# Two-slot buffer for the cumulative-decay rows, with the row loads issued one pair earlier

A Trainium2 kernel in raw Bass, reviewed for correctness before it was run.

## The reference

~~~python
import numpy as np
import jax
import jax.numpy as jnp
def _softmax(x, axis=-1):
    return jax.nn.softmax(x, axis=axis)
def _gelu(x):
    return jax.nn.gelu(x, approximate=True)
def _silu(x):
    return jax.nn.silu(x)
def _sigmoid(x):
    return jax.nn.sigmoid(x)
def _layernorm(x, axis=-1, eps=1e-05):
    m = jnp.mean(x, axis=axis, keepdims=True)
    v = jnp.var(x, axis=axis, keepdims=True)
    return (x - m) / jnp.sqrt(v + eps)
def _scatter_add(tgt, idx, src, axis=0):
    return tgt.at[idx].add(src)
def _segment_sum(src, seg, n):
    return jax.ops.segment_sum(src, seg, n)
kernel_name = 'mk_decoder_preln_d1_seqx_r8_2d7449'
def setup_inputs(seed: int=0):
    np.random.seed(seed)
    _w = jnp.asarray
    def _rec_inputs():
        import jax
        import jax.numpy as jnp
        _rk = jax.random.key(seed)
        x = -0.000125 + 0.9999 * jax.random.normal(jax.random.fold_in(_rk, 1), (2, 256, 512), jnp.float32)
        _lenS = 256 - jax.random.randint(jax.random.fold_in(_rk, 7), (2,), 0, max(1, 256 // 4) + 1, jnp.int32)
        _lenS2 = 512 - jax.random.randint(jax.random.fold_in(_rk, 8), (2,), 0, max(1, 512 // 4) + 1, jnp.int32)
        _ctx_4096P = jax.random.normal(jax.random.fold_in(_rk, 11), (2, 16, 512), jnp.float32)
        _ctx_4096c = jax.random.dirichlet(jax.random.fold_in(_rk, 511), 0.3 * jnp.ones((16,), jnp.float32), (2, 512))
        _ctx_4096t = jnp.einsum('bsk,bkd->bsd', _ctx_4096c, _ctx_4096P)
        _ctx_4096t = _ctx_4096t * jax.lax.rsqrt(jnp.mean(jnp.square(_ctx_4096t)) + 1e-12) * 0.953939
        ctx_4096 = -5.72187e-05 + 0.999849 * (_ctx_4096t + 0.3 * jax.random.normal(jax.random.fold_in(_rk, 611), (2, 512, 512), jnp.float32))
        return (x, ctx_4096)
    x, ctx_4096 = _rec_inputs()
    def _L0_attn_setup():
        import jax, jax.numpy as jnp
        import numpy as np
        H_M, P_M, G_M, N_M, K_CONV, CHUNK = (128, 64, 8, 128, 4, 128)
        D_MODEL = 512
        D_INNER = H_M * P_M
        CONV_DIM = D_INNER + 2 * G_M * N_M
        PROJ_DIM = D_INNER + CONV_DIM + H_M
        EPS = 1e-05
        def segsum(x):
            l = x.shape[-1]
            xe = jnp.broadcast_to(x[..., None], x.shape + (l,))
            m1 = jnp.tril(jnp.ones((l, l), dtype=bool), -1)
            s = jnp.cumsum(jnp.where(m1, xe, 0.0), axis=-2)
            m2 = jnp.tril(jnp.ones((l, l), dtype=bool), 0)
            return jnp.where(m2, s, -jnp.inf)
        def causal_conv(x, w, bconv):
            k = w.shape[1]
            s = x.shape[1]
            xp = jnp.pad(x, ((0, 0), (k - 1, 0), (0, 0)))
            y = sum((xp[:, i:i + s, :] * w[:, i] for i in range(k)))
            return y + bconv
        key = jax.random.key(seed)
        ks = jax.random.split(key, 8)
        B_, S = (1, 256)
        sc = 0.02
        return {'x': jax.random.normal(ks[0], (B_, S, D_MODEL), dtype=jnp.float32), 'norm_w': jnp.ones((D_MODEL,), dtype=jnp.float32), 'in_proj_w': jax.random.normal(ks[1], (PROJ_DIM, D_MODEL), dtype=jnp.float32) * sc, 'conv_w': jax.random.normal(ks[2], (CONV_DIM, K_CONV), dtype=jnp.float32) * 0.2, 'conv_b': jnp.zeros((CONV_DIM,), dtype=jnp.float32), 'dt_bias': jax.random.uniform(ks[3], (H_M,), dtype=jnp.float32) * 0.1, 'A_log': jnp.log(1.0 + 15.0 * jax.random.uniform(ks[4], (H_M,), dtype=jnp.float32)), 'Dp': jnp.ones((H_M,), dtype=jnp.float32), 'gnorm_w': jnp.ones((D_INNER,), dtype=jnp.float32), 'out_proj_w': jax.random.normal(ks[5], (D_MODEL, D_INNER), dtype=jnp.float32) * sc}
    _L0_attn_all = _L0_attn_setup()
    _L0_attn_in = {k: v for k, v in _L0_attn_all.items() if k in ('norm_w', 'in_proj_w', 'conv_w', 'conv_b', 'dt_bias', 'A_log', 'Dp', 'gnorm_w', 'out_proj_w')}
    del _L0_attn_all
    def _L0_xattn_setup():
        import jax, jax.numpy as jnp
        import numpy as np
        QMIN = 0.0
        QMAX = 255.0
        def fake_quant(x, scale, zp):
            s = scale.reshape(())
            z = zp.reshape(())
            q = jnp.clip(jnp.round(x / s + z), QMIN, QMAX)
            return (q - z) * s
        key = jax.random.key(seed)
        k1, k2 = jax.random.split(key)
        B, M, K, N = (4, 256, 512, 512)
        x1 = jax.random.normal(k1, (B, M, K), dtype=jnp.float32)
        x2 = jax.random.normal(k2, (B, K, N), dtype=jnp.float32)
        x1_scale = jnp.full((1,), 8.0 / 255.0, dtype=jnp.float32)
        x1_zp = jnp.full((1,), 128.0, dtype=jnp.float32)
        x2_scale = jnp.full((1,), 8.0 / 255.0, dtype=jnp.float32)
        x2_zp = jnp.full((1,), 128.0, dtype=jnp.float32)
        return {'x1': x1, 'x2': x2, 'x1_scale': x1_scale, 'x1_zp': x1_zp, 'x2_scale': x2_scale, 'x2_zp': x2_zp}
    _L0_xattn_all = _L0_xattn_setup()
    _L0_xattn_in = {k: v for k, v in _L0_xattn_all.items() if k in ('x1_scale', 'x1_zp', 'x2_scale', 'x2_zp')}
    del _L0_xattn_all
    def _L0_ffn_setup():
        import jax, jax.numpy as jnp
        import numpy as np
        NUM_EXPERTS = 4
        HIDDEN = 512
        RANK = 8
        ALPHA = 8.0
        SCALE = ALPHA / RANK
        key = jax.random.key(seed)
        ks = jax.random.split(key, 6)
        B, T, H, E, R = (4, 512, HIDDEN, NUM_EXPERTS, RANK)
        x = jax.random.normal(ks[0], (B, T, H), dtype=jnp.float32)
        W_up = jax.random.normal(ks[1], (H, H), dtype=jnp.float32) / np.sqrt(H)
        gate_w = jax.random.normal(ks[2], (E, H), dtype=jnp.float32) / np.sqrt(H)
        expert_bias = jnp.zeros((E,), dtype=jnp.float32)
        lora_A = jax.random.normal(ks[3], (E, R, H), dtype=jnp.float32) / np.sqrt(H)
        lora_B = jax.random.normal(ks[4], (E, H, R), dtype=jnp.float32) * 0.01
        return {'x': x, 'W_up': W_up, 'gate_w': gate_w, 'expert_bias': expert_bias, 'lora_A': lora_A, 'lora_B': lora_B}
    _L0_ffn_all = _L0_ffn_setup()
    _L0_ffn_in = {k: v for k, v in _L0_ffn_all.items() if k in ('W_up', 'gate_w', 'expert_bias', 'lora_A', 'lora_B')}
    del _L0_ffn_all
    return {'x': x, 'ctx_4096': ctx_4096, 'L0_attn_norm_w': _L0_attn_in['norm_w'], 'L0_attn_in_proj_w': _L0_attn_in['in_proj_w'], 'L0_attn_conv_w': _L0_attn_in['conv_w'], 'L0_attn_conv_b': _L0_attn_in['conv_b'], 'L0_attn_dt_bias': _L0_attn_in['dt_bias'], 'L0_attn_A_log': _L0_attn_in['A_log'], 'L0_attn_Dp': _L0_attn_in['Dp'], 'L0_attn_gnorm_w': _L0_attn_in['gnorm_w'], 'L0_attn_out_proj_w': _L0_attn_in['out_proj_w'], 'L0_xattn_x1_scale': _L0_xattn_in['x1_scale'], 'L0_xattn_x1_zp': _L0_xattn_in['x1_zp'], 'L0_xattn_x2_scale': _L0_xattn_in['x2_scale'], 'L0_xattn_x2_zp': _L0_xattn_in['x2_zp'], 'L0_ffn_W_up': _L0_ffn_in['W_up'], 'L0_ffn_gate_w': _L0_ffn_in['gate_w'], 'L0_ffn_expert_bias': _L0_ffn_in['expert_bias'], 'L0_ffn_lora_A': _L0_ffn_in['lora_A'], 'L0_ffn_lora_B': _L0_ffn_in['lora_B']}
def reference(x, ctx_4096, L0_attn_norm_w, L0_attn_in_proj_w, L0_attn_conv_w, L0_attn_conv_b, L0_attn_dt_bias, L0_attn_A_log, L0_attn_Dp, L0_attn_gnorm_w, L0_attn_out_proj_w, L0_xattn_x1_scale, L0_xattn_x1_zp, L0_xattn_x2_scale, L0_xattn_x2_zp, L0_ffn_W_up, L0_ffn_gate_w, L0_ffn_expert_bias, L0_ffn_lora_A, L0_ffn_lora_B):
    import jax
    import jax.numpy as jnp
    def _L0_attn_ref(x, norm_w, in_proj_w, conv_w, conv_b, dt_bias, A_log, Dp, gnorm_w, out_proj_w):
        import jax, jax.numpy as jnp
        import numpy as np
        H_M, P_M, G_M, N_M, K_CONV, CHUNK = (128, 64, 8, 128, 4, 128)
        D_MODEL = 512
        D_INNER = H_M * P_M
        CONV_DIM = D_INNER + 2 * G_M * N_M
        PROJ_DIM = D_INNER + CONV_DIM + H_M
        EPS = 1e-05
        def segsum(x):
            l = x.shape[-1]
            xe = jnp.broadcast_to(x[..., None], x.shape + (l,))
            m1 = jnp.tril(jnp.ones((l, l), dtype=bool), -1)
            s = jnp.cumsum(jnp.where(m1, xe, 0.0), axis=-2)
            m2 = jnp.tril(jnp.ones((l, l), dtype=bool), 0)
            return jnp.where(m2, s, -jnp.inf)
        def causal_conv(x, w, bconv):
            k = w.shape[1]
            s = x.shape[1]
            xp = jnp.pad(x, ((0, 0), (k - 1, 0), (0, 0)))
            y = sum((xp[:, i:i + s, :] * w[:, i] for i in range(k)))
            return y + bconv
        b, s, _ = x.shape
        residual = x
        h = x * jax.lax.rsqrt(jnp.mean(x * x, axis=-1, keepdims=True) + EPS) * norm_w
        proj = jnp.einsum('bsd,od->bso', h, in_proj_w)
        gate = proj[..., :D_INNER]
        hBC = proj[..., D_INNER:D_INNER + CONV_DIM]
        dt = proj[..., D_INNER + CONV_DIM:]
        hBC = jax.nn.silu(causal_conv(hBC, conv_w, conv_b))
        hid = hBC[..., :D_INNER].reshape(b, s, H_M, P_M)
        B = hBC[..., D_INNER:D_INNER + G_M * N_M].reshape(b, s, G_M, N_M)
        C = hBC[..., D_INNER + G_M * N_M:].reshape(b, s, G_M, N_M)
        dt = jax.nn.softplus(dt + dt_bias)
        A = -jnp.exp(A_log)
        pad = -s % CHUNK
        D_res = Dp[None, None, :, None] * hid
        hid_dt = hid * dt[..., None]
        A_full = A[None, None, :] * dt
        def padseq(t):
            return jnp.pad(t, [(0, 0), (0, pad)] + [(0, 0)] * (t.ndim - 2))
        hid_dt, A_full, Bp, Cp = (padseq(hid_dt), padseq(A_full), padseq(B), padseq(C))
        S = s + pad
        c, l = (S // CHUNK, CHUNK)
        hc = hid_dt.reshape(b, c, l, H_M, P_M)
        Ac = A_full.reshape(b, c, l, H_M).transpose(0, 3, 1, 2)
        rep = H_M // G_M
        Bh = jnp.repeat(Bp.reshape(b, c, l, G_M, N_M), rep, axis=3)
        Ch = jnp.repeat(Cp.reshape(b, c, l, G_M, N_M), rep, axis=3)
        A_cs = jnp.cumsum(Ac, axis=-1)
        L = jnp.exp(segsum(Ac))
        M = jnp.einsum('bcihn,bcjhn->bcijh', Ch, Bh) * jnp.transpose(L, (0, 2, 3, 4, 1))
        Y_diag = jnp.einsum('bcijh,bcjhp->bcihp', M, hc)
        decay_states = jnp.exp(A_cs[..., -1:] - A_cs)
        states = jnp.einsum('bclhn,bhcl,bclhp->bchpn', Bh, decay_states, hc)
        A_last = jnp.pad(A_cs[..., -1], ((0, 0), (0, 0), (1, 0)))
        decay_chunk = jnp.exp(segsum(A_last))
        states_cat = jnp.concatenate([jnp.zeros_like(states[:, :1]), states], axis=1)
        prev_states = jnp.einsum('bhij,bjhpn->bihpn', decay_chunk, states_cat)[:, :-1]
        Y_off = jnp.einsum('bclhn,bchpn,bhcl->bclhp', Ch, prev_states, jnp.exp(A_cs))
        y = (Y_diag + Y_off).reshape(b, S, H_M, P_M)[:, :s] + D_res
        y = y.reshape(b, s, D_INNER)
        yg = y * jax.nn.silu(gate)
        gsz = D_INNER // G_M
        ygr = yg.reshape(b, s, G_M, gsz)
        ygr = ygr * jax.lax.rsqrt(jnp.mean(ygr * ygr, axis=-1, keepdims=True) + EPS)
        y = ygr.reshape(b, s, D_INNER) * gnorm_w
        out = jnp.einsum('bsd,od->bso', y, out_proj_w)
        return residual + out
    def _L0_xattn_ref(x1, x2, x1_scale, x1_zp, x2_scale, x2_zp):
        import jax, jax.numpy as jnp
        import numpy as np
        QMIN = 0.0
        QMAX = 255.0
        def fake_quant(x, scale, zp):
            s = scale.reshape(())
            z = zp.reshape(())
            q = jnp.clip(jnp.round(x / s + z), QMIN, QMAX)
            return (q - z) * s
        q1 = fake_quant(x1, x1_scale, x1_zp)
        q2 = fake_quant(x2, x2_scale, x2_zp)
        return jnp.matmul(q1, q2)
    def _L0_ffn_ref(x, W_up, gate_w, expert_bias, lora_A, lora_B):
        import jax, jax.numpy as jnp
        import numpy as np
        NUM_EXPERTS = 4
        HIDDEN = 512
        RANK = 8
        ALPHA = 8.0
        SCALE = ALPHA / RANK
        B, T, H = x.shape
        E = gate_w.shape[0]
        x_flat = x.reshape(-1, H)
        logits = x_flat @ gate_w.T + expert_bias
        top1 = jnp.argmax(logits, axis=-1)
        one_hot = jax.nn.one_hot(top1, E, dtype=x_flat.dtype)
        base_out = jnp.einsum('bth,oh->bto', x, W_up)
        z = jnp.einsum('nh,erh->ner', x_flat, lora_A)
        d = jnp.einsum('ner,ehr->neh', z, lora_B) * SCALE
        delta = jnp.einsum('neh,ne->nh', d, one_hot)
        return base_out + delta.reshape(B, T, H)
    x = x + _L0_attn_ref(_layernorm(x, axis=-1), L0_attn_norm_w, L0_attn_in_proj_w, L0_attn_conv_w, L0_attn_conv_b, L0_attn_dt_bias, L0_attn_A_log, L0_attn_Dp, L0_attn_gnorm_w, L0_attn_out_proj_w)
    x = x + _L0_xattn_ref(_layernorm(x, axis=-1), ctx_4096, L0_xattn_x1_scale, L0_xattn_x1_zp, L0_xattn_x2_scale, L0_xattn_x2_zp)
    x = x + _L0_ffn_ref(_layernorm(x, axis=-1), L0_ffn_W_up, L0_ffn_gate_w, L0_ffn_expert_bias, L0_ffn_lora_A, L0_ffn_lora_B)
    return x
_drawn_inputs = setup_inputs
def setup_inputs(seed=0):
    import zlib
    import numpy as np
    out = dict(_drawn_inputs(seed))
    spreads = {'L0_attn_norm_w': (1.0, 0.2),
     'L0_attn_conv_b': (0.0, 0.1),
     'L0_attn_Dp': (1.0, 0.2),
     'L0_attn_gnorm_w': (1.0, 0.2),
     'L0_ffn_expert_bias': (0.0, 0.8)}
    factors = {'L0_attn_dt_bias': 8.0,
     'L0_attn_A_log': 4.63,
     'L0_ffn_gate_w': 8.0,
     'L0_ffn_lora_A': 8.0,
     'L0_ffn_lora_B': 8.0}
    for name, (base, spread) in spreads.items():
        noise = np.random.default_rng([zlib.crc32(name.encode()), seed]).standard_normal(out[name].shape)
        drawn = base * np.exp(spread * noise) if base else spread * noise
        out[name] = jnp.asarray(drawn.astype(out[name].dtype))
    for name, factor in factors.items():
        out[name] = (out[name] * factor).astype(out[name].dtype)
    return out
~~~

## The kernel before

This version passed the check below.

Parts that the change does not touch are left out, as marked.

~~~python
from contextlib import ExitStack
import numpy as np
import concourse.bass as bass
from concourse import mybir
P = 128
D_MODEL = 512
KT = D_MODEL // P
TOK = 512
BLK = TOK // P
SEQS, SEQ = 2, 256
GROUPS = 8
PAIRS = 8
HEADS = 16
HD = 64
TILES = 2 * PAIRS + 2
CONVS = PAIRS + 2
WRING = 3
LEAD = 2
RING = 4
HALF = PAIRS // 2
TAPS = 4
PAD_TILES = 4
ROW = 32
EPS = 1e-5
MASKED = -1e30
EXPERTS, RANK = 4, 8
LORA = EXPERTS * RANK
ROUND = float(2 ** 23)
MID = 128.0
# ... lines 30 to 32 left out
ACT = mybir.ActivationFunctionType
ALU = mybir.AluOpType
AX_X = mybir.AxisListType.X
CREDIT = 2
O_CREDIT = 2 * BLK
A_CREDIT = BLK
def decoder_program(nc, x, w_in, conv_tab, d_tab, gn_tab, nw_tab, dtb_tab, alog_tab, w_out, ctx_in,
# ... lines 40 to 43 left out
    with ExitStack() as stack:
        def sem(name):
            return stack.enter_context(nc.semaphore(name))
# ... lines 47 to 59 left out
        acc = put("acc", [P, BLK, D_MODEL], F32)
        ident = put("ident", [P, P], F32)
        ident_bf = put("ident_bf", [P, P], BF16)
        mask_bf = put("mask_bf", [P, BLK, P], BF16)
        ones_f = put("ones_f", [P, 2], F32)
        half_f = put("half_f", [P, BLK], F32)
        ones_r = put("ones_r", [ROW + 2, P], F32R)
        conv_all = put("conv_all", [P, GROUPS, CONVS, TAPS + 1], F32)
        d_all = put("d_all", [P, GROUPS, PAIRS], F32)
        gn_all = put("gn_all", [P, GROUPS, PAIRS], F32)
        cst = put("cst", [P, 8], F32)
        nacs_all = put("nacs_all", [P, BLK, P], F32)
        dt_all = put("dt_all", [P, BLK, P], F32)
        dtd_all = put("dtd_all", [P, SEQS, P], F32)
        conv_g = put("conv_g", [P, CONVS, TAPS + 1], F32)
        d_g = put("d_g", [P, PAIRS], F32)
        gn_g = put("gn_g", [P, PAIRS], F32)
        nacs_g = put("nacs_g", [P, BLK, HEADS], F32)
        dt_g = put("dt_g", [P, BLK, HEADS], F32)
        dtd_g = put("dtd_g", [P, SEQS, HEADS], F32)
        ss_g = put("ss_g", [P, BLK], F32)
        rstd_g = put("rstd_g", [P, BLK], F32)
        stats = put("stats", [P, BLK, 6], F32)
        mv = put("mv", [P, BLK, 2], F32)
        var_e = put("var_e", [P, BLK], F32)
        rstd_t = put("rstd_t", [P, BLK], F32)
        hid = put("hid", [P, RING, TOK], F32)
        gate = put("gate", [P, RING, TOK], F32)
        b_t = put("b_t", [P, TOK], F32)
        c_t = put("c_t", [P, TOK], F32)
        c_cur = put("c_cur", [P, SEQS, P], F32)
        b_tok = put("b_tok", [P, SEQS, P], F32)
        cb = put("cb", [P, BLK, P], F32)
        rows = put("rows", [ROW + 2, TOK], F32R)
        decay = put("decay", [P, 2, 2, TOK], F32)
        eacs = put("eacs", [P, 2, 2, SEQS, P], F32)
        c_dec = put("c_dec", [P, 2, 2, SEQS, P], F32)
        hc = put("hc", [P, 2, BLK, P], F32)
        hcd = put("hcd", [P, 2, SEQS, P], F32)
        prev = put("prev", [P, 2, SEQS, P], F32)
        y1 = put("y1", [P, TOK], F32)
        yg = put("yg", [P, 2, TOK], F32)
        ysq = put("ysq", [P, 2, TOK], F32)
        ysum = put("ysum", [P, TOK], F32)
        o_part = put("o_part", [P, BLK, D_MODEL], F32)
        cacc = put("cacc", [P, 2, SEQS, SEQ], F32)
        th = put("th", [P, 2, TOK], F32)
        thg = put("thg", [P, TOK], F32)
        wo_raw = put("wo_raw", [P, 2, D_MODEL], F32)
        h_hi = put("h_hi", [P, KT, TOK], F32R)
        h_lo = put("h_lo", [P, KT, TOK], F32R)
        w_raw = put("w_raw", [P, WRING, D_MODEL], F32)
        w_hi = put("w_hi", [P, WRING, D_MODEL], F32R)
        w_lo = put("w_lo", [P, WRING, D_MODEL], F32R)
        y_hi = put("y_hi", [P, PAIRS, TOK], F32R)
        y_lo = put("y_lo", [P, PAIRS, TOK], F32R)
        wo_hi = put("wo_hi", [P, PAIRS, D_MODEL], F32R)
        wo_lo = put("wo_lo", [P, PAIRS, D_MODEL], F32R)
        assert top[0] <= nc.sbuf_usable_end, (top[0], nc.sbuf_usable_end)
        at = [place["y_hi"]]
        xt = put("xt", [P, BLK, D_MODEL], F32, at)
        hs = put("hs", [P, BLK, D_MODEL], F32, at)
        wdt_raw = put("wdt_raw", [P, D_MODEL], F32, at)
        wdt_hi = put("wdt_hi", [P, D_MODEL], F32R, at)
        wdt_lo = put("wdt_lo", [P, D_MODEL], F32R, at)
        dtx = put("dtx", [P, TOK], F32, at)
        ex = put("ex", [P, TOK], F32, at)
# ... lines 127 to 149 left out
        inv = put("inv", [P, 2], F32, at)
        shift = put("shift", [P, 2], F32, at)
        s12 = put("s12", [P, 4], F32, at)
        rsum = put("rsum", [P, BLK], F32, at)
        assert at[0] <= place["y_hi"]
        at = [place["hid"]]
        n_t = put("n_t", [P, BLK, D_MODEL], F32, at)
        n_tt = put("n_tt", [P, KT, TOK], F32, at)
        assert at[0] <= place["b_t"]
        at = [place["decay"]]
        lvl1 = put("lvl1", [P, BLK, D_MODEL], BF16, at)
        lvl1_t = put("lvl1_t", [P, KT, TOK], BF16, at)
        col = put("col", [P, SEQS, D_MODEL], F32, at)
        lb = put("lb", [LORA, D_MODEL], F32, at)
        zm_t = put("zm_t", [LORA, BLK, P], F32, at)
        zl = put("zl", [P, BLK, LORA + EXPERTS], F32, at)
        lmax = put("lmax", [P, BLK], F32, at)
        hit = put("hit", [P, BLK, EXPERTS], F32, at)
        none_yet = put("none_yet", [P, BLK, EXPERTS], F32, at)
        zm = put("zm", [P, BLK, LORA], F32, at)
        assert at[0] <= place["y1"]
        ps_p = [stack.enter_context(nc.psum_tensor(f"ps_p{i}", [P, TOK], F32)) for i in range(2)]
        ps_a = stack.enter_context(nc.psum_tensor("ps_a", [P, 2, TOK], F32))
        ps_t = stack.enter_context(nc.psum_tensor("ps_t", [P, TOK], F32))
        ps_y = stack.enter_context(nc.psum_tensor("ps_y", [P, TOK], F32))
        ps_o = stack.enter_context(nc.psum_tensor("ps_o", [P, TOK], F32))
        ps_x = stack.enter_context(nc.psum_tensor("ps_x", [P, TOK], F32))
        x_in = [sem(f"x_in{b}") for b in range(BLK)]
        tabs_in = sem("tabs_in")
        wdt_in = sem("wdt_in")
        w_in_s = [sem(f"w_in{i}") for i in range(WRING)]
        wo_in_s = [sem(f"wo_in{i}") for i in range(2)]
        rows_out = sem("rows_out")
        rows_in = sem("rows_in")
        ctx_in = [sem(f"ctx_in{s}") for s in range(SEQS)]
        ffn_in = sem("ffn_in")
        stored = sem("stored")
        pool_pre = sem("pool_pre")
        vec_pre = sem("vec_pre")
        act_pre = sem("act_pre")
        pe_pre = sem("pe_pre")
        w_hi_made = sem("w_hi_made")
        w_lo_made = sem("w_lo_made")
        proj_made = sem("proj_made")
        tapped = sem("tapped")
        conved = sem("conved")
        conv_tanh = sem("conv_tanh")
        silu_made = sem("silu_made")
        gate_tanh = sem("gate_tanh")
        gate_made = sem("gate_made")
        conv_tab_set = sem("conv_tab_set")
        out_tab_set = sem("out_tab_set")
        head_tabs = sem("head_tabs")
        hid_turned = sem("hid_turned")
        acs_spread = sem("acs_spread")
        acs_masked = sem("acs_masked")
        e_made = sem("e_made")
        l_made = sem("l_made")
        hc_made = sem("hc_made")
        hcd_made = sem("hcd_made")
        m_made = sem("m_made")
        c_copied = sem("c_copied")
        cdec_made = sem("cdec_made")
        state_made = sem("state_made")
        prev_made = sem("prev_made")
        y_made = sem("y_made")
        y1_made = sem("y1_made")
# ... lines 217 to 254 left out
        out_made = sem("out_made")
        def past(eng, s, count):
            if isinstance(count, int) and count < 1:
                return
            eng.wait_ge(s, count)
        def following(g, u, by):
            return (g + (u + by) // PAIRS, (u + by) % PAIRS)
        def exists(last, u, by):
            return not last or u + by < PAIRS
        def run_steps(eng, step):
            for u in range(HALF):
                step(0, u, False, u)
            with eng.Fori(0, GROUPS - 1) as g:
                for u in range(HALF, PAIRS):
                    step(g, u, False, None)
                for u in range(HALF):
                    step(g + 1, u, False, None)
            for u in range(HALF, PAIRS):
                step(GROUPS - 1, u, True, None)
        def projects(u, last, first):
            return exists(last, u, LEAD) and (first is None or u + LEAD >= RING)
        def hid_tile(u):
            return 2 + 2 * u
        def gate_tile(u):
            return 3 + 2 * u
        def conv_of(t):
            return t if t < 2 else 1 + t // 2
        def free_slot(g, u):
            return O_CREDIT + 2 * BLK * g - (BLK if u < HALF else 0)
        def turn_bank(k):
            return ps_t if k % 2 == 0 else ps_y
        def turn_bank_bf(k):
            return turn_bank(k)[:, 0:TOK // 2].bitcast(BF16)
        last_group = GROUPS - 1
        block = stack.enter_context(nc.Block())
        @block.sync
        def _(sp):
            def load_w(p, t):
                past(sp, w_lo_made, TILES * p + t - WRING + 1)
                sp.dma_start(w_raw[:, t % WRING, :],
                             w_in[bass.ds(TILES * p + t, 1)].rearrange("o p d -> p (o d)")
                             ).then_inc(w_in_s[t % WRING], 16)
            def load_wo(g, u):
                past(sp, wo_lo_made, CREDIT + PAIRS * g + u - 1)
                sp.dma_start(wo_raw[:, u % 2, :],
                             w_out[bass.ds(PAIRS * g + u, 1)].rearrange("o p d -> p (o d)")
                             ).then_inc(wo_in_s[u % 2], 16)
            def load_rows(g, u):
                past(sp, acs_spread, PAIRS * g + u)
                for h in range(2):
                    sp.dma_start(rows[ROW * h:ROW * h + 2, :].bitcast(F32),
                                 acs_rows[:, bass.ds(PAIRS * g + u, 1), h].rearrange("s o t -> s (o t)")
                                 ).then_inc(rows_in, 16)
            for b in range(BLK):
                sp.dma_start(xt[:, b], x_blocks[:, b]).then_inc(x_in[b], 16)
            sp.dma_start(wdt_raw[:], w_in[TILES * GROUPS]).then_inc(wdt_in, 16)
            for dst, src in ((nw, nw_tab), (dtb, dtb_tab), (alog, alog_tab), (conv_all, conv_tab)):
                sp.dma_start(dst[:], src).then_inc(tabs_in, 16)
            for t in range(WRING):
                load_w(0, t)
            for dst, src in ((d_all, d_tab), (gn_all, gn_tab)):
                sp.dma_start(dst[:], src).then_inc(tabs_in, 16)
            sp.dma_start(cst[:], consts.to_broadcast([P, 8])).then_inc(tabs_in, 16)
            load_w(0, 3)
            load_w(0, 4)
            sp.wait_ge(vec_pre, V_ACS_SPLIT)
            for i, part in enumerate((acs_hi, acs_lo)):
                sp.dma_start(acs_rows[i].rearrange("q h t -> (q h) t"), part[:].bitcast(F32)
                             ).then_inc(rows_out, 16)
            load_w(0, 5)
            load_w(0, 6)
            sp.wait_ge(rows_out, 32)
            load_rows(0, 0)
            for t in range(2, 2 + 2 * RING):
                load_w(0, t + 5)
            load_wo(0, 0)
            load_wo(0, 1)
            load_rows(0, 1)
            def step(g, u, last, first):
                if first != 0 and exists(last, u, 1):
                    load_rows(*following(g, u, 1))
                if projects(u, last, first):
                    load_w(*weights_ahead(g, u, 0))
                if exists(last, u, 2):
                    load_wo(*following(g, u, 2))
                if projects(u, last, first):
                    load_w(*weights_ahead(g, u, 1))
                    if u == 5 and not last or u == 6:
                        load_w(*weights_ahead(g, u, 2))
            def weights_ahead(g, u, i):
                p, v = following(g, u, LEAD)
                t = hid_tile(v) + i - (1 if u == 6 else 0)
                return p, t + 5
            run_steps(sp, step)
            sp.wait_ge(proj_made, TILES * GROUPS)
            sp.wait_ge(w_lo_made, TILES * GROUPS + 2)
            for s_w in range(WRING):
                sp.wait_ge(w_in_s[s_w], 16 * ((TILES * GROUPS + 4 - s_w) // WRING + 1))
            for b in range(SEQS):
                sp.dma_start(ctx_raw[:, b], ctx_tiles[:, b]).then_inc(ctx_in[b], 16)
            sp.dma_start(wup[:], w_up).then_inc(ffn_in, 16)
            sp.dma_start(wz[:], w_z).then_inc(ffn_in, 16)
            sp.wait_ge(y_made, CREDIT + PAIRS * GROUPS)
            sp.dma_start(lb[:], lora_b).then_inc(ffn_in, 16)
            for b in range(BLK):
                sp.wait_ge(out_made, b + 1)
                sp.dma_start(out_blocks[:, b], acc[:, b, :]).then_inc(stored, 16)
            sp.wait_ge(stored, 16 * BLK)
        @block.gpsimd
        def _(pool):
            nc.gpsimd.memset(half_f[:], -0.5).then_inc(pool_pre, 1)
            for i, ap in enumerate((ident, ident_bf, mask_bf)):
                nc.gpsimd.memset(ap[:], 0.0).then_inc(pool_pre, 1)
            nc.gpsimd.memset(ones_f[:], 1.0).then_inc(pool_pre, 1)
# ... lines 369 to 399 left out
            c_decayed(0, 0)
            def step(g, u, last, first):
                if exists(last, u, 1):
                    c_decayed(*following(g, u, 1))
                low_part(g, u)
                if u == 0 and first is None:
                    norm(g - 1)
            run_steps(pool, step)
# ... lines 408 to 414 left out
        def _(act):
# ... lines 416 to 421 left out
            def hi_part(p, t):
                act.wait_ge(w_in_s[t % WRING], 96 * p + 16 * (t // WRING + 1))
                past(act, proj_made, TILES * p + t - WRING + 1)
                nc.scalar.activation(w_hi[:, t % WRING, :], w_raw[:, t % WRING, :],
                                     ACT.Copy).then_inc(w_hi_made, 1)
# ... lines 427 to 436 left out
            def tap(p, t):
                i = conv_of(t)
                act.wait_ge(proj_made, TILES * p + t + 1)
                past(act, silu_made, CONVS * p + i - 1)
                nc.scalar.activation(cacc[:, i % 2].rearrange("c b t -> c (b t)"), ps_p[t % 2][:],
                                     ACT.Identity, bias=conv_g[:, i, TAPS:TAPS + 1],
# ... lines 443 to 448 left out
            def tanh_gate(p, u):
                act.wait_ge(proj_made, TILES * p + gate_tile(u) + 1)
                past(act, gate_made, PAIRS * p + u)
                nc.scalar.activation(thg[:], ps_p[1][:], ACT.Tanh, scale=0.5).then_inc(gate_tanh, 1)
            def exp_rows(g, u):
                act.wait_ge(acs_spread, PAIRS * g + u + 1)
                act.wait_ge(cdec_made, CREDIT + PAIRS * g + u - 1)
                nc.scalar.activation(
                    eacs[:, u % 2], ps_a[:].rearrange("n h (b c i) -> n h b c i", b=SEQS, c=2)[:, :, :, 1, :],
                    ACT.Exp).then_inc(e_made, 1)
            def exp_decay(g, u):
# ... lines 460 to 463 left out
                for h in range(2):
                    for b in range(BLK):
                        ins = nc.scalar.activation(
                            decay[:, u % 2, h, b * P:(b + 1) * P], ps_a[:, h, b * P:(b + 1) * P], ACT.Exp,
                            bias=nacs_g[:, b, 2 * u + h:2 * u + h + 1])
                ins.then_inc(l_made, 1)
# ... lines 470 to 487 left out
            def keep_bc(g):
                act.wait_ge(b_turned, g + 1)
                past(act, state_made, CREDIT + PAIRS * g)
                nc.scalar.copy(b_tok[:], ps_t[:, 0:2 * P].rearrange("n (b c) -> n b c", b=SEQS)
                               ).then_inc(btok_made, 1)
# ... lines 493 to 520 left out
            for u in range(1, RING):
# ... lines 522 to 527 left out
                tanh_gate(0, u)
            def step(g, u, last, first):
                near = exists(last, u, 1)
                ahead = projects(u, last, first)
                p, v = following(g, u, LEAD)
                nxt = following(g, u, 1)
                if u == 7 and near:
                    keep_bc(nxt[0])
                if near:
                    exp_rows(*nxt)
                    exp_decay(*nxt)
                high_and_square(g, u)
                if u == 6 and ahead:
                    hi_part(p, 3)
                    tap(p, 1)
                if ahead:
                    hi_part(p, hid_tile(v) + 2)
                    tap(p, hid_tile(v))
                    hi_part(p, hid_tile(v) + 3)
                if u == 6 and ahead:
                    tanh_conv(p, 1)
                if near:
# ... lines 550 to 557 left out
                if u == 4 or u == 7:
                    keep_half(g, 1 if u == 4 else 3)
                if u == 5 and not last:
                    hi_part(g + 1, 2)
                    act.wait_ge(conv_tab_set, g + 2)
# ... lines 563 to 570 left out
            for s in range(SEQS):
                for k in range(KT):
                    act.wait_ge(n_turned, KT * s + k + 1)
                    nc.scalar.copy(n_tt[:, k, 2 * s * P:2 * (s + 1) * P],
                                   turn_bank(k)[:, 0:2 * P]).then_inc(n_kept, 1)
        @block.tensor
        def _(pe):
            pe.sem_inc(y_made, CREDIT)
            pe.sem_inc(state_made, CREDIT)
            pe.sem_inc(o_made, O_CREDIT)
            pe.sem_inc(ss_summed, 1)
            def three(bank, stat_hi, stat_lo, mov_hi, mov_lo, first, last):
                nc.tensor.matmul(bank, stat_hi, mov_hi, start=first, stop=False)
                nc.tensor.matmul(bank, stat_lo, mov_hi, start=False, stop=False)
                return nc.tensor.matmul(bank, stat_hi, mov_lo, start=False, stop=last)
            pe.wait_ge(pool_pre, G_CONST)
            for k in range(KT):
                if k >= 2:
                    pe.wait_ge(vec_pre, V_HLO + k - 2)
                for b in range(BLK):
                    if k == 0:
                        pe.wait_ge(vec_pre, V_HS + b)
                    ins = nc.tensor.transpose(turn_bank(k)[:, b * P:(b + 1) * P],
                                              hs[:, b, k * P:(k + 1) * P], ident[:])
                ins.then_inc(pe_pre, 1)
# ... lines 596 to 598 left out
                ins = three(ps_x[:], wdt_hi[:, k * P:(k + 1) * P], wdt_lo[:, k * P:(k + 1) * P],
                            h_hi[:, k, :], h_lo[:, k, :], k == 0, k == KT - 1)
            ins.then_inc(pe_pre, 1)
            def project(p, t):
                pe.wait_ge(w_lo_made, TILES * p + t + 1)
                if t == 0:
                    past(pe, conved, 3 * CONVS * p)
                elif t == 1:
                    past(pe, gate_made, PAIRS * p)
                elif t == 2:
                    past(pe, conved, 3 * (CONVS * p + 1))
                elif t == 3:
                    past(pe, conved, 3 * (CONVS * p + 2))
                elif t % 2 == 0:
                    pe.wait_ge(conved, 3 * (CONVS * p + conv_of(t)))
                else:
                    pe.wait_ge(gate_made, PAIRS * p + t // 2 - 1)
                s = t % WRING
                for k in range(KT):
                    w = slice(k * P, (k + 1) * P)
                    ins = three(ps_p[t % 2][:], w_hi[:, s, w], w_lo[:, s, w], h_hi[:, k, :], h_lo[:, k, :],
                                k == 0, k == KT - 1)
                ins.then_inc(proj_made, 1)
            def turn_hid(g, u):
                past(pe, hcd_made, PAIRS * g + u)
                if u == 0:
                    pe.wait_ge(btok_made, g + 1)
                pe.wait_ge(silu_made, CONVS * g + 2 + u + 1)
                for b in range(BLK):
                    ins = nc.tensor.transpose(ps_t[:, b * P:(b + 1) * P],
                                              hid[:, u % RING, b * P:(b + 1) * P], ident[:])
                ins.then_inc(hid_turned, 1)
            def spread(g, u):
                pe.wait_ge(rows_in, 32 * PAIRS * g + 32 * (u + 1))
                past(pe, l_made, PAIRS * g + u)
                for h in range(2):
                    r = slice(ROW * h, ROW * h + 2)
                    ins = nc.tensor.matmul(ps_a[:, h, :], ones_r[r, :], rows[r, :], start=True, stop=True)
                ins.then_inc(acs_spread, 1)
            def add_mask(g, u):
                pe.wait_ge(e_made, PAIRS * g + u + 1)
                for h in range(2):
                    ins = nc.tensor.matmul(ps_a[:, h, :], ident_bf[:],
                                           mask_bf[:].rearrange("j b i -> j (b i)"),
                                           start=False, stop=True, skip_group_check=True)
                ins.then_inc(acs_masked, 1)
            def states(g, u):
                pe.wait_ge(hcd_made, PAIRS * g + u + 1)
                if u == 0:
                    pe.wait_ge(cb_kept, g + 1)
                    pe.wait_ge(btok_made, g + 1)
                else:
                    pe.wait_ge(prev_made, CREDIT + PAIRS * g + u)
                if u == 2:
                    past(pe, ss_kept, g)
                for b in range(SEQS):
                    ins = nc.tensor.matmul(ps_x[:, b * P:(b + 1) * P], b_tok[:, b, :],
                                           hcd[:, u % 2, b, :], start=True, stop=True)
                ins.then_inc(state_made, 1)
            def scan(g, u):
                pe.wait_ge(m_made, PAIRS * g + u + 1)
                pe.wait_ge(hc_made, PAIRS * g + u + 1)
                pe.wait_ge(prev_made, CREDIT + PAIRS * g + u + 1)
                pe.wait_ge(cdec_made, CREDIT + PAIRS * g + u + 1)
                past(pe, y1_made, PAIRS * g + u)
                r = u % 2
                for b in range(BLK):
                    for h in range(2):
                        ch = slice(h * HD, (h + 1) * HD)
                        dst = ps_y[ch, b * P:(b + 1) * P]
                        ins = nc.tensor.matmul(dst, hc[:, r, b, ch], decay[:, r, h, b * P:(b + 1) * P],
                                               start=True, stop=(b % 2 == 0))
                    if b % 2 == 1:
                        for h in range(2):
                            ch = slice(h * HD, (h + 1) * HD)
                            dst = ps_y[ch, b * P:(b + 1) * P]
                            ins = nc.tensor.matmul(dst, prev[:, r, b // 2, ch], c_dec[:, r, h, b // 2, :],
                                                   start=False, stop=True)
                ins.then_inc(y_made, 1)
            def group_products(g):
                pe.wait_ge(silu_made, CONVS * g + 2)
                past(pe, hcd_made, PAIRS * g)
                for b in range(SEQS):
                    ins = nc.tensor.transpose(ps_t[:, b * P:(b + 1) * P],
                                              b_t[:, 2 * b * P:(2 * b + 1) * P], ident[:])
                ins.then_inc(b_turned, 1)
                past(pe, prev_made, CREDIT + PAIRS * g)
                for b in range(BLK):
                    ins = nc.tensor.matmul(ps_x[:, b * P:(b + 1) * P], b_t[:, b * P:(b + 1) * P],
                                           c_t[:, b * P:(b + 1) * P], start=True, stop=True)
                ins.then_inc(cb_made, 1)
            def sum_squares(g):
                pe.wait_ge(ysum_made, CREDIT + PAIRS * g + PAIRS)
                if not (isinstance(g, int) and g == last_group):
                    pe.wait_ge(prev_made, CREDIT + PAIRS * g + PAIRS + 2)
                for b in range(BLK):
                    ins = nc.tensor.matmul(ps_x[:, b:b + 1], ysum[:, b * P:(b + 1) * P], ones_f[:, 0:1],
                                           start=True, stop=True)
                ins.then_inc(ss_summed, 1)
            def out_half(g, half, b):
                if b == 0:
                    pe.wait_ge(y_lo_made, CREDIT + PAIRS * g + HALF * (half + 1))
                    pe.wait_ge(wo_lo_made, CREDIT + PAIRS * g + HALF * (half + 1))
                if half == 0 and b == 0:
                    pe.wait_ge(o_added, A_CREDIT + 2 * BLK * g)
                elif half == 0 or b == 0:
# ... lines 705 to 707 left out
                t = slice(b * P, (b + 1) * P)
                for u in range(HALF * half, HALF * (half + 1)):
                    ins = three(ps_o[:], y_hi[:, u, t], y_lo[:, u, t], wo_hi[:, u, :], wo_lo[:, u, :],
                                u % HALF == 0, u % HALF == HALF - 1)
                ins.then_inc(o_made, 1)
            for t in range(4):
                project(0, t)
            pe.wait_ge(vec_pre, V_ACS)
            for b in range(BLK):
                ins = nc.tensor.transpose(ps_y[:, b * P:(b + 1) * P], acs_h[:, b * P:(b + 1) * P], ident[:])
            ins.then_inc(pe_pre, 1)
            for b in range(BLK):
                ins = nc.tensor.transpose(ps_t[:, b * P:(b + 1) * P], dt_h[:, b * P:(b + 1) * P], ident[:])
            ins.then_inc(pe_pre, 1)
            pe.wait_ge(vec_pre, V_DTD)
            for b in range(SEQS):
                ins = nc.tensor.transpose(ps_x[:, b * P:(b + 1) * P], dtd_h[:, b, :], ident[:])
            ins.then_inc(pe_pre, 1)
            pe.wait_ge(vec_pre, V_TOK)
# ... lines 727 to 732 left out
            for t in range(5, 2 + 2 * RING):
                project(0, t)
            def step(g, u, last, first):
                near = exists(last, u, 1)
                ahead = projects(u, last, first)
                p, v = following(g, u, LEAD)
                nxt = following(g, u, 1)
                if u == 7 and near:
                    group_products(nxt[0])
                    spread(*nxt)
# ... lines 743 to 746 left out
                if near:
                    add_mask(*nxt)
                if u == 7 and near:
                    turn_hid(*nxt)
                if u == 4 or u == 7:
                    out_half(g, 0, 0 if u == 4 else 2)
                if u == 6 and ahead:
                    project(p, 1)
                if ahead:
                    project(p, hid_tile(v))
                if near:
                    states(*nxt)
                if u == 0 and first is None:
                    sum_squares(g - 1)
                if u < HALF and first is None:
                    out_half(g - 1, 1, u)
                if ahead:
                    project(p, gate_tile(v))
                if u == 4 or u == 7:
                    out_half(g, 0, 1 if u == 4 else 3)
                if u == 5 and not last:
                    project(g + 1, 0)
            run_steps(pe, step)
            for s in range(SEQS):
                pe.wait_ge(lvl2_made, s + 1)
                for k in range(KT):
                    ins = nc.tensor.matmul(ps_p[s][:], ones_bf[:], lvl2[:, s, k, :], start=(k == 0),
                                           stop=(k == KT - 1))
                ins.then_inc(col_summed, 1)
# ... lines 776 to 778 left out
            for s in range(SEQS):
                for k in range(KT):
                    past(pe, lvl1_kept, KT * s + k - 1)
                    for b in (2 * s, 2 * s + 1):
                        if k == 0:
                            pe.wait_ge(lvl1_made, b + 1)
                        ins = nc.tensor.transpose(turn_bank_bf(k)[:, b % 2 * P:(b % 2 + 1) * P],
                                                  lvl1[:, b, k * P:(k + 1) * P], ident_bf[:])
                    ins.then_inc(lvl1_turned, 1)
            x_banks = [ps_o, ps_a[:, 0, :], ps_a[:, 1, :], ps_p[0]]
            for s in range(SEQS):
                pe.wait_ge(lvl1_kept, KT * (s + 1))
                if s == 0:
                    pe.wait_ge(o_added, A_CREDIT + 2 * BLK * GROUPS)
                for b in (2 * s, 2 * s + 1):
                    for k in range(KT):
                        ins = nc.tensor.matmul(ps_x[:, b:b + 1], lvl1_t[:, k, b * P:(b + 1) * P],
                                               ones_bf[:, 0:1], start=(k == 0), stop=(k == KT - 1))
                ins.then_inc(row_summed, 1)
                for b in (2 * s, 2 * s + 1):
                    if b == 3:
                        pe.wait_ge(vec_chain, C_COL)
                    for k in range(KT):
                        ins = nc.tensor.matmul(x_banks[b][:], lvl1_t[:, k, b * P:(b + 1) * P],
                                               lvl2[:, s, k, :], start=(k == 0), stop=(k == KT - 1))
                    ins.then_inc(x_made, 1)
                if s == 0:
                    pe.wait_ge(rows_kept, 1)
            nz = LORA + EXPERTS
            f_banks = [ps_o, ps_a[:, 0, :], ps_a[:, 1, :], ps_p[0]]
            for s in range(SEQS):
                blocks = (2 * s, 2 * s + 1)
                for k in range(KT):
                    past(pe, n_kept, KT * s + k - 1)
                    for b in blocks:
                        if k == 0:
                            pe.wait_ge(n_made, b + 1)
                        ins = nc.tensor.transpose(turn_bank(k)[:, b % 2 * P:(b % 2 + 1) * P],
                                                  n_t[:, b, k * P:(k + 1) * P], ident[:])
                    ins.then_inc(n_turned, 1)
# ... lines 819 to 824 left out
                for b in blocks:
                    for k in range(KT):
                        ins = nc.tensor.matmul(ps_x[:, b * nz:(b + 1) * nz], n_tt[:, k, b * P:(b + 1) * P],
                                               wz[:, k, :], start=(k == 0), stop=(k == KT - 1))
                ins.then_inc(z_made, 1)
                for b in blocks:
                    for k in range(KT):
                        nc.tensor.matmul(f_banks[b][:], n_tt[:, k, b * P:(b + 1) * P], wup[:, k, :],
                                         start=(k == 0), stop=False)
            for s in range(SEQS):
                blocks = (2 * s, 2 * s + 1)
                pe.wait_ge(zm_made, s + 1)
                for b in blocks:
                    ins = nc.tensor.transpose(ps_p[1][0:LORA, b * P:(b + 1) * P], zm[:, b, :], ident[:])
                ins.then_inc(zm_turned, 1)
                pe.wait_ge(zmt_kept, s + 1)
                for b in blocks:
                    nc.tensor.matmul(f_banks[b][:], zm_t[:, b, :], lb[:], start=False,
                                     stop=True).then_inc(f_made, 1)
        @block.vector
        def _(dve):
# ... lines 846 to 877 left out
            for b in range(BLK):
                dve.wait_ge(vec_pre, V_MS + 1 + b)
                n = mark(nc.vector.tensor_scalar(hs[:, b, :], acc[:, b, :], rms[:, b:b + 1], None, ALU.mult))
                assert n == V_HS + b
            n = mark(nc.vector.tensor_copy(ones_r[:], one_row[0:ROW + 2, :]))
            dve.wait_ge(tabs_in, 16 * 7)
            mark(nc.vector.tensor_scalar_mul(conv_all[:], conv_all[:], 0.5))
# ... lines 885 to 954 left out
            def silu(p, t):
# ... lines 956 to 958 left out
                if i == 1:
                    past(dve, c_copied, p)
                nc.vector.scalar_tensor_tensor(
                    out=dst, in0=th[:, i % 2, :], scalar=1.0, in1=cacc[:, i % 2].rearrange("c b t -> c (b t)"),
# ... lines 963 to 1071 left out
            for u in range(1, RING):
# ... lines 1073 to 1076 left out
                silu_gate(0, u)
            def step(g, u, last, first):
                near = exists(last, u, 1)
                ahead = projects(u, last, first)
# ... lines 1081 to 1258 left out
G_CONST = 9
V_VAR = 2 * BLK + 1
V_WDT = V_VAR + 1
V_MS = V_WDT + 4
V_HS = V_MS + BLK + 1
V_HLO = V_HS + BLK + 2
V_DTX = V_HLO + KT
V_ACS = V_DTX + 2 + 5 + 6 + 4 + BLK
V_ACS_SPLIT = V_ACS + 2
V_DTD = V_ACS_SPLIT + 1
V_TOK = V_DTD + 3
PE_ACS_T = 6
C_COL = 9 + 2 * SEQS + SEQS
def kernel(**inputs):
# ... lines 1273 to 1311 left out
    for name, value in arrays.items():
        value = np.ascontiguousarray(value)
        feeds["in_" + name] = value
        args.append(nc.dram_tensor("in_" + name, value.shape, F32, kind="ExternalInput").ap())
    acs_rows = nc.dram_tensor("acs_rows", (2, GROUPS * PAIRS, 2, TOK), F32, kind="Internal").ap()
    out = nc.dram_tensor("out", a["x"].shape, F32, kind="ExternalOutput").ap()
# ... lines 1318 to 1321 left out
~~~

## The change

The per-pair rows that `spread` broadcasts across partitions used one buffer, so each load had to wait for the previous pair's broadcast and then sat directly ahead of the next one. The change gives `rows` two slots indexed by `u % 2`, each with its own arrival semaphore. Row loads now run two pairs ahead, so the DMA latency is hidden behind a whole step of compute. Both first loads are issued in the prologue as soon as the rows are in DRAM.

~~~diff
--- before.py
+++ after.py
@@ -89,9 +89,9 @@
         c_t = put("c_t", [P, TOK], F32)
         c_cur = put("c_cur", [P, SEQS, P], F32)
         b_tok = put("b_tok", [P, SEQS, P], F32)
         cb = put("cb", [P, BLK, P], F32)
-        rows = put("rows", [ROW + 2, TOK], F32R)
+        rows = put("rows", [ROW + 2, 2, TOK], F32R)
         decay = put("decay", [P, 2, 2, TOK], F32)
         eacs = put("eacs", [P, 2, 2, SEQS, P], F32)
         c_dec = put("c_dec", [P, 2, 2, SEQS, P], F32)
         hc = put("hc", [P, 2, BLK, P], F32)
@@ -179,9 +179,9 @@
         wdt_in = sem("wdt_in")
         w_in_s = [sem(f"w_in{i}") for i in range(WRING)]
         wo_in_s = [sem(f"wo_in{i}") for i in range(2)]
         rows_out = sem("rows_out")
-        rows_in = sem("rows_in")
+        rows_in = [sem(f"rows_in{i}") for i in range(2)]
         ctx_in = [sem(f"ctx_in{s}") for s in range(SEQS)]
         ffn_in = sem("ffn_in")
         stored = sem("stored")
         pool_pre = sem("pool_pre")
@@ -299,13 +299,13 @@
                 sp.dma_start(wo_raw[:, u % 2, :],
                              w_out[bass.ds(PAIRS * g + u, 1)].rearrange("o p d -> p (o d)")
                              ).then_inc(wo_in_s[u % 2], 16)
             def load_rows(g, u):
-                past(sp, acs_spread, PAIRS * g + u)
+                past(sp, acs_spread, PAIRS * g + u - 1)
                 for h in range(2):
-                    sp.dma_start(rows[ROW * h:ROW * h + 2, :].bitcast(F32),
+                    sp.dma_start(rows[ROW * h:ROW * h + 2, u % 2, :].bitcast(F32),
                                  acs_rows[:, bass.ds(PAIRS * g + u, 1), h].rearrange("s o t -> s (o t)")
-                                 ).then_inc(rows_in, 16)
+                                 ).then_inc(rows_in[u % 2], 16)
             for b in range(BLK):
                 sp.dma_start(xt[:, b], x_blocks[:, b]).then_inc(x_in[b], 16)
             sp.dma_start(wdt_raw[:], w_in[TILES * GROUPS]).then_inc(wdt_in, 16)
             for dst, src in ((nw, nw_tab), (dtb, dtb_tab), (alog, alog_tab), (conv_all, conv_tab)):
@@ -324,16 +324,16 @@
             load_w(0, 5)
             load_w(0, 6)
             sp.wait_ge(rows_out, 32)
             load_rows(0, 0)
+            load_rows(0, 1)
             for t in range(2, 2 + 2 * RING):
                 load_w(0, t + 5)
             load_wo(0, 0)
             load_wo(0, 1)
-            load_rows(0, 1)
             def step(g, u, last, first):
-                if first != 0 and exists(last, u, 1):
-                    load_rows(*following(g, u, 1))
+                if exists(last, u, 2):
+                    load_rows(*following(g, u, 2))
                 if projects(u, last, first):
                     load_w(*weights_ahead(g, u, 0))
                 if exists(last, u, 2):
                     load_wo(*following(g, u, 2))
@@ -628,13 +628,13 @@
                     ins = nc.tensor.transpose(ps_t[:, b * P:(b + 1) * P],
                                               hid[:, u % RING, b * P:(b + 1) * P], ident[:])
                 ins.then_inc(hid_turned, 1)
             def spread(g, u):
-                pe.wait_ge(rows_in, 32 * PAIRS * g + 32 * (u + 1))
+                pe.wait_ge(rows_in[u % 2], 32 * HALF * g + 32 * (u // 2 + 1))
                 past(pe, l_made, PAIRS * g + u)
                 for h in range(2):
                     r = slice(ROW * h, ROW * h + 2)
-                    ins = nc.tensor.matmul(ps_a[:, h, :], ones_r[r, :], rows[r, :], start=True, stop=True)
+                    ins = nc.tensor.matmul(ps_a[:, h, :], ones_r[r, :], rows[r, u % 2, :], start=True, stop=True)
                 ins.then_inc(acs_spread, 1)
             def add_mask(g, u):
                 pe.wait_ge(e_made, PAIRS * g + u + 1)
                 for h in range(2):
~~~

## The check

The check is the build for the chip, then a run in the instruction-level simulator with its race detector on. The run must end, and the outputs must be finite and agree with the reference within bounds. The ways it can end:

A. it passes
B. a data race: two accesses to the same memory (SBUF, PSUM or DRAM) that nothing orders, a PSUM bank conflict among them
C. a semaphore race: a wait that different increments can meet, or an increment or clear that is not ordered with a wait and can change what the wait sees
D. deadlock or hang: instructions wait on each other for ever, whether the build finds the cycle, the simulator stops, or the run times out
E. NaN or inf turns up in an output or on the way
F. wrong values: finite, but they differ from the reference by more than the check allows
G. a read of memory that was never written or still holds another tile's data, or an access out of bounds
H. the build refuses the kernel: no space, an operand or instruction that the hardware rules do not allow, or a check of the builder such as low-precision accumulation
I. the chip stops the program with an error

## The review, before the run

**Slot reuse (`rows`).** The writers are the two DMAs of `load_rows`. The only reader shown is the pair of matmuls in `spread`. Number the pairs n = 8g + u.
- Since `PAIRS` is 8, the parity of n equals the parity of u, so slots alternate across group borders too.
- Load n overwrites what spread n-2 read. `past(sp, acs_spread, PAIRS * g + u - 1)` demands n-1 completed spreads, so spread n-2 is done.
- The increment sits on the h = 1 matmul, the last reader, and PE matmuls complete in order.
- Loads 0 and 1 compute -1 and 0 and skip the wait. Both slots are then untouched.
- At a border, step (g,6) loads (g+1,0) and waits for 8g+7, which is spread (g,6). That is the right one.

**Arrival counts.** Each load adds 2 × 16 to `rows_in[u % 2]`, four loads per parity per group.
- `32 * HALF * g + 32 * (u // 2 + 1)` gives 32 for (0,0) and (0,1), 128 for (0,6) and (0,7), 160 for (1,0), and 1024 for (7,6) and (7,7). These match the loads issued.
- Load n+2 on the same semaphore is issued only after spread n, which has already waited for load n. Increments of two loads therefore never mix within one parity.
- Loads n and n+1 can be in flight together, but on separate semaphores. This is the one-semaphore-per-in-flight-slot rule of the Trainium skill's page "DMA: Bandwidth & Descriptors". One shared semaphore would have been a fault here.

**Trip coverage.** The prologue issues loads 0 and 1. Step n issues n+2 under `exists(last, u, 2)`. The first half covers 2 to 5, the seven loop trips cover 6 to 61, and the last half issues 62 and 63 at u = 4 and 5. Every pair is loaded once.

**Deadlock.** Step n now waits for n+1 spreads, the same value at the same place as before.
- Step 0 waits for one spread. The old prologue's `load_rows(0, 1)` waited for that at the same point in the SP stream.
- Spread n+1 needs load n+1, which is issued one step earlier than before.
- Of the last two steps, one loses a wait and neither gains one.

**DRAM.** Both prologue loads follow `sp.wait_ge(rows_out, 32)`, so moving `load_rows(0, 1)` up does not pass the writes of `acs_rows`.

**Implied ordering.** PE used to learn more of SP's progress through `rows_in`, because load n came a step later. PE's own waits cover what it touches: `l_made` for `ps_a`, `w_lo_made` for weights, and `wo_lo_made` and `y_lo_made` in `out_half`. The tail loads wait on `proj_made`, `w_lo_made` and `y_made`, not on the dropped `acs_spread` waits.

**Space.** `rows` grows by 2048 bytes per partition. Summing the visible persistent `put` calls gives about 205,248 bytes before and 207,296 after, ahead of any alignment. The Trainium skill's page "SBUF — State Buffer" puts trn2's usable size near 208 KiB, or 212,992 bytes. About 5.6 KB remains for padding and a nonzero base. The allocator itself is not shown.

**Overlays.** The regions at `hid` (ending by `b_t`) and at `decay` (ending by `y1`) keep their inner distances. The region at `y_hi` shifts whole. The region asserted to end by `y_hi` appears, from SP's waits before the `ctx_raw` loads, to start around `h_hi`. None of these seems to cross `rows`.

**Shapes and dtype.** `rows[r, u % 2, :]` is a contiguous [2, 512] operand, starting at partition 0 or 32 as before. The DMA destination has the same shape as the rearranged source, and the bitcast keeps the element width. No unwritten partition is read. The slots cover disjoint bytes.

**Semaphore budget and numerics.** One more semaphore still leaves fewer than the 256 on the core, of which some are reserved, going by the visible declarations. No arithmetic changes.

The place that deserves the least trust is the space assertion, followed by any use of `rows` or `rows_in` in the omitted lines.

Chances: A 93%, B 1.5%, C 1%, D 1%, E 0.3%, F 0.7%, G 0.5%, H 1.8%, I 0.2%.

Forecast: A

## The result

The version passed the check.

## An earlier try

An earlier version of this change failed with a data race:

~~~text
RaceCondition: Single-core race (core 0)
WRITE(rows_82) without proper synchronization with prior op READ(rows_82) which is PE instruction #179, but this WRITE is only synchronized with PE instructions through #162. The current op is SDMA packets on HWDGE queue of SP (qSPDynamicHW) engines 0,1 (#35 on engine 0).
Prior Instruction I-1934 :  PE Matmult wait:S[l_made]>=1 out=[dt.float32@ps_a_set:[[1024, 128], [1, 512]]] in=[dt.float32r@rows_82_set+512:[[1024, 2], [1, 512]], dt.float32r@ones_r_55_set:[[128, 2], [1, 128]]] start_tensor_calc=True stop_tensor_calc=True tile_size=(32, 128) tile_position=(0, 0) 
Current Instruction I-205 :  SP DMACopy out=[dt.float32@rows_82_set+512:[[1024, 2], [1, 512]]] in=[dt.float32@acs_rows_set+1024:[[65536, 2], [1, 512]]] queue=qSPDynamicHW mode=Copy oob_is_err=True cce_op=AluOpType.bypass single_packet=False ant_dge_precooked=True  update:S[rows_in1]+=16
~~~

From that version to this one:

~~~diff
--- before.py
+++ after.py
@@ -324,19 +324,18 @@
             load_w(0, 5)
             load_w(0, 6)
             sp.wait_ge(rows_out, 32)
             load_rows(0, 0)
             load_rows(0, 1)
             for t in range(2, 2 + 2 * RING):
                 load_w(0, t + 5)
             load_wo(0, 0)
             load_wo(0, 1)
-            load_rows(0, 1)
             def step(g, u, last, first):
                 if exists(last, u, 2):
                     load_rows(*following(g, u, 2))
                 if projects(u, last, first):
                     load_w(*weights_ahead(g, u, 0))
                 if exists(last, u, 2):
                     load_wo(*following(g, u, 2))
                 if projects(u, last, first):
                     load_w(*weights_ahead(g, u, 1))
~~~

## Which parts matter

Each of these was run through the same check:

- the change without its part at lines 303 to 307 (from `past(sp, acs_spread, PAIRS * g + u)`) of the kernel before: was refused by the build ("AssertionError: in_.size() = 1024, out.size() = 2048 in_.shape = (2, 512), out.shape = (2, 2, 512) /   line 1318, in kernel: decoder_program(nc, *args, acs_rows, out) /   line 290, in decoder_program: @block.sync")

## Why

**Slot reuse.** The readers of `rows` are the two matmuls of `spread`, and the writers are the two DMAs of `load_rows`. With n = 8g + u, load n overwrites the slot that spread n-2 read. The line `past(sp, acs_spread, PAIRS * g + u - 1)` requires n-1 finished spreads, which are spreads 0 to n-2. The increment sits on the last matmul of `spread`. Because `PAIRS` is even, `u % 2` keeps alternating over a group border.

**The first two loads.** For loads 0 and 1 that count is -1 and 0, so `past` returns without a wait. This relies on each being issued once, into a slot nobody has read yet.

The earlier try decides this point, because it issued `load_rows(0, 1)` a second time after `load_wo(0, 1)`.
- The reported read has offset 512 in `rows`, which is slot 1 on partition 0, so h = 0. Its wait `S[l_made]>=1` equals `PAIRS * g + u` for pair (0,1), so this is `spread(0, 1)`.
- The reported write goes to the same offset from `acs_rows_set+1024`. One pair is 2 × 512 elements, so this is pair 1, h = 0.
- In the passing version the wait of `spread(0, 1)` for 32 on `rows_in[1]` orders the remaining load of that pair before this read, so the reported write is most likely the duplicate.

Removing the duplicate made the check pass. The duplicate would also have put an extra 32 on `rows_in[1]`, so `spread(0, 3)`, waiting for 64, could have gone before its own load. Only the data race was reported; that second effect was not run.

**Each pair is loaded once.** The prologue gives loads 0 and 1. Under `if exists(last, u, 2):` the first half gives 2 to 5, the seven loop trips 6 to 61, and the last half 62 and 63.

**Arrival counts.** `pe.wait_ge(rows_in[u % 2], 32 * HALF * g + 32 * (u // 2 + 1))` matches four loads of 32 per parity per group, from 32 for pair (0,0) to 1024 for pair (7,6). Load n+2 is issued only after spread n, which had already waited for load n, so two loads never mix on one semaphore.

The split into two semaphores matters by the Trainium skill's page "DMA: Bandwidth & Descriptors". A two-partition load on SP uses k = 2 engines, and the tool message does name engines 0,1. The sequencer then posts the other 14 at once. Four such DMAs on one shared semaphore would reach 56 before any data had landed, past the 32 that pair 0 waits for. This was not run.

**No new circular wait.** SP's step n issues load n+2, which waits for n+1 spreads. The old code waited for the same number at that place, and in the old prologue `load_rows(0, 1)` waited for one.

**What the runs leave open.** The run with the old `load_rows` lines was refused because a (2, 512) source met a (2, 2, 512) destination. It shows that the slot index must go with the new shape. It says nothing about the `- 1` in the wait. With a count one lower, this wait alone would no longer require spread n-2 to have finished before load n; not run. No run shows whether the change saves time.

## On a chip

The simulator pass does not show how the row loads land on silicon or whether issuing them earlier saves time; no chip run is shown. By the DMA page named above, only the full increment means that the data has landed, and the code's waits ask for the full 32 of both halves.

## The review in hindsight

The review was right, and its trip count covers the point on which the earlier try failed: "Every pair is loaded once." Counting prologue, first half, loop and last half separately is exactly what exposes the earlier try, where pair (0,1) would have been counted twice. Its remark that loads 0 and 1 "compute -1 and 0 and skip the wait. Both slots are then untouched" gives the other half: the guard does nothing for these two, so their safety rests on there being only one of each.

The closing choice of what to trust least, the space assertion, named a part that the printed code could not settle, since the allocator is not shown. The build accepted the extra 2048 bytes. The fault that did occur in this change's history sat at the unguarded prologue loads, which the review had checked for the version before it.

The statement that one shared semaphore "would have been a fault here" follows from the skill page and the number of loads in flight, but no run tested it.

## What to carry to other kernels

When a load is moved earlier and a buffer gains slots, count every issue of each load over prologue, loop and tail, and look for the old call left in its former place. The first loads into fresh slots often have a wait that evaluates to nothing, so a repeated first load can be an unordered write. Give each slot that can be in flight its own semaphore, and check that a slot's next load is issued only after the wait on its previous one and after the slot's last reader has finished.
